# Second attention: a longer look-ahead for the query-side scores and row maxima, with the maximum transposes and their transfer one slot earlier

A Trainium2 kernel in raw Bass, reviewed for correctness before it was run.

## The reference

~~~python
import numpy as np
import jax
import jax.numpy as jnp
def _softmax(x, axis=-1):
    return jax.nn.softmax(x, axis=axis)
def _gelu(x):
    return jax.nn.gelu(x, approximate=True)
def _silu(x):
    return jax.nn.silu(x)
def _sigmoid(x):
    return jax.nn.sigmoid(x)
def _layernorm(x, axis=-1, eps=1e-05):
    m = jnp.mean(x, axis=axis, keepdims=True)
    v = jnp.var(x, axis=axis, keepdims=True)
    return (x - m) / jnp.sqrt(v + eps)
def _scatter_add(tgt, idx, src, axis=0):
    return tgt.at[idx].add(src)
def _segment_sum(src, seg, n):
    return jax.ops.segment_sum(src, seg, n)
kernel_name = 'mk_xattn_ffn_d2_seqx_r8_b511b6'
def setup_inputs(seed: int=0):
    np.random.seed(seed)
    _w = jnp.asarray
    def _rec_inputs():
        import jax
        import jax.numpy as jnp
        _rk = jax.random.key(seed)
        x = -0.0002928 + 1 * jax.random.normal(jax.random.fold_in(_rk, 1), (4, 256, 128), jnp.float32)
        _lenS = 256 - jax.random.randint(jax.random.fold_in(_rk, 7), (4,), 0, max(1, 256 // 4) + 1, jnp.int32)
        _lenS2 = 512 - jax.random.randint(jax.random.fold_in(_rk, 8), (4,), 0, max(1, 512 // 4) + 1, jnp.int32)
        _ctx_1024P = jax.random.normal(jax.random.fold_in(_rk, 11), (4, 16, 128), jnp.float32)
        _ctx_1024c = jax.random.dirichlet(jax.random.fold_in(_rk, 511), 0.3 * jnp.ones((16,), jnp.float32), (4, 512))
        _ctx_1024t = jnp.einsum('bsk,bkd->bsd', _ctx_1024c, _ctx_1024P)
        _ctx_1024t = _ctx_1024t * jax.lax.rsqrt(jnp.mean(jnp.square(_ctx_1024t)) + 1e-12) * 0.953939
        ctx_1024 = -1.39393e-06 + 0.999914 * (_ctx_1024t + 0.3 * jax.random.normal(jax.random.fold_in(_rk, 611), (4, 512, 128), jnp.float32))
        _validS = jnp.arange(256)[None, :] < _lenS[:, None]
        _validS2 = jnp.arange(512)[None, :] < _lenS2[:, None]
        _causal = jnp.tril(jnp.ones((256, 256), dtype=bool))
        mask_BxSxS2_bf1 = jnp.ones((4, 256, 512), dtype=bool)
        mask_Bx1xSxS2_ik1 = jnp.where(jnp.broadcast_to(_validS2[:, None, None, :], (4, 1, 256, 512)), 1, 0).astype(jnp.int32)
        return (x, ctx_1024, mask_BxSxS2_bf1, mask_Bx1xSxS2_ik1)
    x, ctx_1024, mask_BxSxS2_bf1, mask_Bx1xSxS2_ik1 = _rec_inputs()
    def _L0_xattn_setup():
        import jax, jax.numpy as jnp
        import numpy as np
        DIM = 128
        HEAD_DIM = 64
        NUM_HEADS = DIM // HEAD_DIM
        SCALE = HEAD_DIM ** (-0.5)
        key = jax.random.key(seed)
        k_x, k_ctx, k_wq, k_wkv, k_wo = jax.random.split(key, 5)
        B, N, M = (2, 256, 256)
        x = jax.random.normal(k_x, (B, N, DIM), dtype=jnp.float32)
        context = jax.random.normal(k_ctx, (B, M, DIM), dtype=jnp.float32)
        mask = jnp.ones((B, N, M), dtype=bool)
        s = DIM ** (-0.5)
        Wq = jax.random.normal(k_wq, (DIM, DIM), dtype=jnp.float32) * s
        Wkv = jax.random.normal(k_wkv, (DIM, 2 * DIM), dtype=jnp.float32) * s
        Wo = jax.random.normal(k_wo, (DIM, DIM), dtype=jnp.float32) * s
        return {'x': x, 'context': context, 'mask': mask, 'Wq': Wq, 'Wkv': Wkv, 'Wo': Wo}
    _L0_xattn_all = _L0_xattn_setup()
    _L0_xattn_in = {k: v for k, v in _L0_xattn_all.items() if k in ('Wq', 'Wkv', 'Wo')}
    del _L0_xattn_all
    def _L0_ffn_setup():
        import jax, jax.numpy as jnp
        import numpy as np
        DIM = 128
        def _reference_tuple_inner(x, W_r, W_k, W_v, mu_r, mu_k):
            B, T, C = x.shape
            x_prev = jnp.concatenate([jnp.zeros((B, 1, C), x.dtype), x[:, :-1, :]], axis=1)
            xr = mu_r * x + (1.0 - mu_r) * x_prev
            xk = mu_k * x + (1.0 - mu_k) * x_prev
            r = jax.nn.sigmoid(jnp.einsum('btc,dc->btd', xr, W_r))
            k = jnp.einsum('btc,dc->btd', xk, W_k)
            k_act = jnp.square(jax.nn.relu(k))
            out = r * jnp.einsum('btc,dc->btd', k_act, W_v)
            new_state = x[:, -1, :]
            return (out, new_state)
        key = jax.random.key(seed)
        ks = jax.random.split(key, 6)
        B, T, C = (8, 256, DIM)
        x = jax.random.normal(ks[0], (B, T, C), dtype=jnp.float32)
        s = 1.0 / np.sqrt(C)
        W_r = jax.random.uniform(ks[1], (C, C), jnp.float32, -s, s)
        W_k = jax.random.uniform(ks[2], (C, C), jnp.float32, -s, s)
        W_v = jax.random.uniform(ks[3], (C, C), jnp.float32, -s, s)
        mu_r = jax.random.uniform(ks[4], (C,), jnp.float32)
        mu_k = jax.random.uniform(ks[5], (C,), jnp.float32)
        return {'x': x, 'W_r': W_r, 'W_k': W_k, 'W_v': W_v, 'mu_r': mu_r, 'mu_k': mu_k}
    _L0_ffn_all = _L0_ffn_setup()
    _L0_ffn_in = {k: v for k, v in _L0_ffn_all.items() if k in ('W_r', 'W_k', 'W_v', 'mu_r', 'mu_k')}
    del _L0_ffn_all
    def _L1_xattn_setup():
        import jax, jax.numpy as jnp
        import numpy as np
        import math
        D_MODEL = 128
        NUM_HEADS = 16
        D_K = D_MODEL // NUM_HEADS
        B, S = (2, 256)
        def _split_heads(x):
            b, s, _ = x.shape
            return x.reshape(b, s, NUM_HEADS, D_K).transpose(0, 2, 1, 3)
        key = jax.random.key(seed)
        ks = jax.random.split(key, 13)
        scale = 1.0 / math.sqrt(D_MODEL)
        inp = {'q': jax.random.normal(ks[0], (B, S, D_MODEL), jnp.float32), 'k': jax.random.normal(ks[1], (B, S, D_MODEL), jnp.float32), 'v': jax.random.normal(ks[2], (B, S, D_MODEL), jnp.float32), 'mask': jax.random.randint(ks[3], (B, 1, S, S), 0, 2, jnp.int32), 'wQ_w': jax.random.normal(ks[4], (D_MODEL, D_MODEL), jnp.float32) * scale, 'wQ_b': jax.random.normal(ks[5], (D_MODEL,), jnp.float32) * scale, 'wK_w': jax.random.normal(ks[6], (D_MODEL, D_MODEL), jnp.float32) * scale, 'wK_b': jax.random.normal(ks[7], (D_MODEL,), jnp.float32) * scale, 'wV_w': jax.random.normal(ks[8], (D_MODEL, D_MODEL), jnp.float32) * scale, 'wV_b': jax.random.normal(ks[9], (D_MODEL,), jnp.float32) * scale, 'wO_w': jax.random.normal(ks[10], (D_MODEL, D_MODEL), jnp.float32) * scale, 'wO_b': jax.random.normal(ks[11], (D_MODEL,), jnp.float32) * scale}
        return inp
    _L1_xattn_all = _L1_xattn_setup()
    _L1_xattn_in = {k: v for k, v in _L1_xattn_all.items() if k in ('wQ_w', 'wQ_b', 'wK_w', 'wK_b', 'wV_w', 'wV_b', 'wO_w', 'wO_b')}
    del _L1_xattn_all
    def _L1_ffn_setup():
        import jax, jax.numpy as jnp
        import numpy as np
        S, B, H, I, E = (64, 2, 128, 352, 8)
        key = jax.random.key(seed)
        ks = jax.random.split(key, 5)
        return {'hidden_states': jax.random.normal(ks[0], (S, B, H), dtype=jnp.float32), 'router_w': jax.random.normal(ks[1], (E, H), dtype=jnp.float32) * 0.02, 'gate_w': jax.random.normal(ks[2], (E, I, H), dtype=jnp.float32) * 0.02, 'up_w': jax.random.normal(ks[3], (E, I, H), dtype=jnp.float32) * 0.02, 'down_w': jax.random.normal(ks[4], (E, H, I), dtype=jnp.float32) * 0.02}
    _L1_ffn_all = _L1_ffn_setup()
    _L1_ffn_in = {k: v for k, v in _L1_ffn_all.items() if k in ('router_w', 'gate_w', 'up_w', 'down_w')}
    del _L1_ffn_all
    return {'x': x, 'ctx_1024': ctx_1024, 'mask_BxSxS2_bf1': mask_BxSxS2_bf1, 'mask_Bx1xSxS2_ik1': mask_Bx1xSxS2_ik1, 'L0_xattn_Wq': _L0_xattn_in['Wq'], 'L0_xattn_Wkv': _L0_xattn_in['Wkv'], 'L0_xattn_Wo': _L0_xattn_in['Wo'], 'L0_ffn_W_r': _L0_ffn_in['W_r'], 'L0_ffn_W_k': _L0_ffn_in['W_k'], 'L0_ffn_W_v': _L0_ffn_in['W_v'], 'L0_ffn_mu_r': _L0_ffn_in['mu_r'], 'L0_ffn_mu_k': _L0_ffn_in['mu_k'], 'L1_xattn_wQ_w': _L1_xattn_in['wQ_w'], 'L1_xattn_wQ_b': _L1_xattn_in['wQ_b'], 'L1_xattn_wK_w': _L1_xattn_in['wK_w'], 'L1_xattn_wK_b': _L1_xattn_in['wK_b'], 'L1_xattn_wV_w': _L1_xattn_in['wV_w'], 'L1_xattn_wV_b': _L1_xattn_in['wV_b'], 'L1_xattn_wO_w': _L1_xattn_in['wO_w'], 'L1_xattn_wO_b': _L1_xattn_in['wO_b'], 'L1_ffn_router_w': _L1_ffn_in['router_w'], 'L1_ffn_gate_w': _L1_ffn_in['gate_w'], 'L1_ffn_up_w': _L1_ffn_in['up_w'], 'L1_ffn_down_w': _L1_ffn_in['down_w']}
def reference(x, ctx_1024, mask_BxSxS2_bf1, mask_Bx1xSxS2_ik1, L0_xattn_Wq, L0_xattn_Wkv, L0_xattn_Wo, L0_ffn_W_r, L0_ffn_W_k, L0_ffn_W_v, L0_ffn_mu_r, L0_ffn_mu_k, L1_xattn_wQ_w, L1_xattn_wQ_b, L1_xattn_wK_w, L1_xattn_wK_b, L1_xattn_wV_w, L1_xattn_wV_b, L1_xattn_wO_w, L1_xattn_wO_b, L1_ffn_router_w, L1_ffn_gate_w, L1_ffn_up_w, L1_ffn_down_w):
    import jax
    import jax.numpy as jnp
    def _L0_xattn_ref(x, context, mask, Wq, Wkv, Wo):
        import jax, jax.numpy as jnp
        import numpy as np
        DIM = 128
        HEAD_DIM = 64
        NUM_HEADS = DIM // HEAD_DIM
        SCALE = HEAD_DIM ** (-0.5)
        B, N, C = x.shape
        M = context.shape[1]
        H, D = (NUM_HEADS, HEAD_DIM)
        q = (x @ Wq).reshape(B, N, H, D).transpose(0, 2, 1, 3)
        kv = (context @ Wkv).reshape(B, M, 2, H, D).transpose(2, 0, 3, 1, 4)
        k, v = (kv[0], kv[1])
        attn = jnp.einsum('bhnd,bhmd->bhnm', q, k) * SCALE
        attn = jnp.where(mask[:, None, :, :], attn, -jnp.inf)
        attn = jax.nn.softmax(attn, axis=-1)
        out = jnp.einsum('bhnm,bhmd->bhnd', attn, v)
        out = out.transpose(0, 2, 1, 3).reshape(B, N, C)
        return out @ Wo
    def _L0_ffn_ref(x, W_r, W_k, W_v, mu_r, mu_k):
        import jax, jax.numpy as jnp
        import numpy as np
        DIM = 128
        def _reference_tuple_inner(x, W_r, W_k, W_v, mu_r, mu_k):
            B, T, C = x.shape
            x_prev = jnp.concatenate([jnp.zeros((B, 1, C), x.dtype), x[:, :-1, :]], axis=1)
            xr = mu_r * x + (1.0 - mu_r) * x_prev
            xk = mu_k * x + (1.0 - mu_k) * x_prev
            r = jax.nn.sigmoid(jnp.einsum('btc,dc->btd', xr, W_r))
            k = jnp.einsum('btc,dc->btd', xk, W_k)
            k_act = jnp.square(jax.nn.relu(k))
            out = r * jnp.einsum('btc,dc->btd', k_act, W_v)
            new_state = x[:, -1, :]
            return (out, new_state)
        return _reference_tuple_inner(x, W_r, W_k, W_v, mu_r, mu_k)[0]
    def _L1_xattn_ref(q, k, v, mask, wQ_w, wQ_b, wK_w, wK_b, wV_w, wV_b, wO_w, wO_b):
        import jax, jax.numpy as jnp
        import numpy as np
        import math
        D_MODEL = 128
        NUM_HEADS = 16
        D_K = D_MODEL // NUM_HEADS
        B, S = (2, 256)
        def _split_heads(x):
            b, s, _ = x.shape
            return x.reshape(b, s, NUM_HEADS, D_K).transpose(0, 2, 1, 3)
        qh = _split_heads(q @ wQ_w.T + wQ_b)
        kh = _split_heads(k @ wK_w.T + wK_b)
        vh = _split_heads(v @ wV_w.T + wV_b)
        scores = jnp.einsum('bhsd,bhtd->bhst', qh, kh) / math.sqrt(D_K)
        scores = jnp.where(mask == 0, jnp.float32(-1000000000.0), scores)
        attn = jax.nn.softmax(scores, axis=-1)
        out = jnp.einsum('bhst,bhtd->bhsd', attn, vh)
        out = out.transpose(0, 2, 1, 3).reshape(q.shape[0], -1, D_MODEL)
        return out @ wO_w.T + wO_b
    def _L1_ffn_ref(hidden_states, router_w, gate_w, up_w, down_w):
        import jax, jax.numpy as jnp
        import numpy as np
        S, B, H, I, E = (64, 2, 128, 352, 8)
        router_logits = jnp.einsum('sbh,eh->sbe', hidden_states, router_w)
        routing_indices = jnp.argmax(router_logits, axis=-1)
        out = jnp.zeros_like(hidden_states)
        for e in range(E):
            mask = (routing_indices == e)[..., None]
            xe = jnp.where(mask, hidden_states, 0.0)
            g = jnp.einsum('sbh,ih->sbi', xe, gate_w[e])
            u = jnp.einsum('sbh,ih->sbi', xe, up_w[e])
            ye = jnp.einsum('sbi,hi->sbh', jax.nn.silu(g) * u, down_w[e])
            out = out + jnp.where(mask, ye, 0.0)
        return out
    x = x + _L0_xattn_ref(_layernorm(x, axis=-1), ctx_1024, mask_BxSxS2_bf1, L0_xattn_Wq, L0_xattn_Wkv, L0_xattn_Wo)
    x = x + _L0_ffn_ref(_layernorm(x, axis=-1), L0_ffn_W_r, L0_ffn_W_k, L0_ffn_W_v, L0_ffn_mu_r, L0_ffn_mu_k)
    x = x + _L1_xattn_ref(_layernorm(x, axis=-1), ctx_1024, ctx_1024, mask_Bx1xSxS2_ik1, L1_xattn_wQ_w, L1_xattn_wQ_b, L1_xattn_wK_w, L1_xattn_wK_b, L1_xattn_wV_w, L1_xattn_wV_b, L1_xattn_wO_w, L1_xattn_wO_b)
    x = x + _L1_ffn_ref(_layernorm(x, axis=-1), L1_ffn_router_w, L1_ffn_gate_w, L1_ffn_up_w, L1_ffn_down_w)
    return x
_drawn_inputs = setup_inputs
def setup_inputs(seed=0):
    import zlib
    import numpy as np
    out = dict(_drawn_inputs(seed))
    spreads = {}
    factors = {'L0_ffn_W_r': 3.493,
     'L0_ffn_mu_r': 7.997,
     'L1_xattn_wQ_b': 3.136,
     'L1_xattn_wK_b': 8.0,
     'L1_ffn_router_w': 7.82,
     'L1_ffn_gate_w': 7.367,
     'L1_ffn_up_w': 7.352,
     'L1_ffn_down_w': 7.365}
    for name, (base, spread) in spreads.items():
        noise = np.random.default_rng([zlib.crc32(name.encode()), seed]).standard_normal(out[name].shape)
        drawn = base * np.exp(spread * noise) if base else spread * noise
        out[name] = jnp.asarray(drawn.astype(out[name].dtype))
    for name, factor in factors.items():
        out[name] = (out[name] * factor).astype(out[name].dtype)
    return out
~~~

## The kernel before

This version passed the check below.

Parts that the change does not touch are left out, as marked.

~~~python
import concourse.bass as bass
from concourse import mybir
from contextlib import ExitStack
F32 = mybir.dt.float32
BF16 = mybir.dt.bfloat16
I32 = mybir.dt.int32
U32 = mybir.dt.uint32
ALU = mybir.AluOpType
ACT = mybir.ActivationFunctionType
AX_X = mybir.AxisListType.X
P = 128
B, SQ, SK, D = 4, 256, 512, 128
QT, KT = SQ // P, SK // P
TILES = B * QT
TOK = B * SQ
H0, D0 = 2, 64
H1, D1 = 16, 8
SPLIT = 3
ROWS = SPLIT * SPLIT * D1
GH = 4
GROUPS = H1 // GH
UNITS = B * GROUPS
MROWS = 2 * GH
R = MROWS + ROWS
E, I = 8, 352
ITILES = [(0, 128), (128, 128), (256, 96)]
HALF = P // 2
PHASE_BATCHES = (range(B // 2), range(B // 2, B))
PHASE_TOK = tuple(SQ * len(bs) for bs in PHASE_BATCHES)
PHASE_STEPS = tuple((E + (n - E) // HALF + 1) // 2 for n in PHASE_TOK)
PHASE_AT = (0, PHASE_STEPS[0])
STEPS = sum(PHASE_STEPS)
BIN_HALVES = tuple(n // HALF for n in PHASE_TOK)
BINS_ROWS = tuple(HALF * (E * n + 2 * k - n) for n, k in zip(BIN_HALVES, PHASE_STEPS))
EXPERT = 2 * I + 3 * D
STAGES = 7
STAGES_SOONER = 3
BIG = float(2 ** 32)
EPS = 1e-5
VW = D1 + 1
ROW = 2 * D + 1
NO_TOKEN = 1 << 20
YBUFS = 8
W_SIZES = [("Wq0", 128), ("Wk0", 128), ("Wv0", 128), ("Wo0", 256), ("Wr", 128), ("Wk", 128), ("Wv", 128),
           ("wQ", 128), ("wK", 128), ("wV", 128), ("wO", 128), ("router", E), ("mu_r", 1), ("mu_k", 1),
           ("bQ", 1), ("bK", 1), ("bV", 128), ("bO", 128)]
W_FIRST = 3 * 128
C_SIZES = [("ident", 128), ("tri", 128), ("rank8", 64), ("floor8", 64), ("thresholds", E * BIN_HALVES[0]), ("upto", 64), ("bins", QT * E),
           ("ids", TILES), ("row0", PHASE_STEPS[0]), ("slot_tile", 2 * PHASE_STEPS[0] * E)]
C_FIRST = 128
def columns(sizes):
    at, out = 0, {}
    for name, n in sizes:
        out[name] = (at, at + n)
        at += n
    return out, at
WCOL, WTOT = columns(W_SIZES)
CCOL, CTOT = columns(C_SIZES)
N0 = B * H0 * QT
SLOTS = N0 + 2
PLACE = {name: "A" for name in ("lnT", "q", "PV", "l2T", "rr", "vv", "l3T", "wO", "nT", "lg")}
PLACE |= {name: "M" for name in ("k0_", "wo", "kk", "fm", "oT", "pos", "Q")}
PLACE |= {name: "T" for name in ("v0_", "K", "V")}
MOVED = {}
AHEAD = 2
EARLY_AT = {"Q": 13, "parts": 13, "n0": -7, "q": -5, "k0_": -5, "PV": 5, "kk": 9, "wo": 6, "s2": 6, "n2": 7, "fm": 8, "n3": 12, "l2T": 8}
LATE_AT = {"k2": 9, "V": 4, "l3T": 12, "s0": -8, "rr": 9, "lnT": -6, "v0_": 2, "vv": 11, "s3": 11, "K": 3}
def beside0(offsets, extra):
    out = {u: list(extra.get(u, ())) for u in range(SLOTS)}
    for name, at in offsets.items():
        for b in range(AHEAD if at < 0 else 0, B):
            if 0 <= 4 * b + at < SLOTS:
                out[4 * b + at].append((name, b))
    return out
EARLY0 = beside0(EARLY_AT, {2: [("mix", 0)]})
LATE0 = beside0(LATE_AT, {5: [("c1k", 0)], 7: [("c1", 0)], 9: [("c1k", 1)], 10: [("c1", 1)], 13: [("c1k", 2), ("c1", 2)],
                          14: [("c1k", 3), ("c1", 3)]})
FIRST_Q = {15: (0, 4), 16: (4, 8), 17: (8, 12)}
LEAD = 6
BINS_FILLED_AT = {(2, 0): 0, (8, 0): 1}
BESIDE1 = {
    (0, 0): [("wo", 3)], (0, 1): [("s2", 3)], (0, 2): [("vv", 2)],
    (1, 0): [("s3", 2), ("n2", 3)], (1, 1): [("n3", 2)], (1, 2): [("l3T", 2)], (1, 3): [("l2T", 3)],
    (2, 1): [("Q", 2)], (2, 2): [("rr", 3)],
    (3, 0): [("parts", 2)], (3, 1): [("kk", 3)],
    (4, 0): [("k2", 3)], (4, 1): [("fm", 3)], (4, 2): [("vv", 3)],
    (5, 0): [("s3", 3)], (5, 1): [("oT", 0), ("n3", 3)], (5, 2): [("l3T", 3)], (5, 3): [("wO", 0)],
    (6, 0): [("s4", 0)], (6, 1): [("Q", 3)],
    (7, 0): [("n4", 0)], (7, 1): [("parts", 3)], (7, 2): [("nT", 0)], (7, 3): [("lg", 0)], (8, 0): [("hot", 0)], (8, 1): [("pos", 0)],
    (9, 1): [("oT", 1)], (9, 2): [("wO", 1)], (10, 0): [("s4", 1)], (11, 0): [("n4", 1)], (11, 2): [("nT", 1)],
    (11, 3): [("lg", 1)], (12, 0): [("hot", 1)], (12, 1): [("pos", 1)],
    (13, 1): [("oT", 2)], (13, 2): [("wO", 2)], (13, 3): [("s4", 2)], (14, 0): [("n4", 2)], (14, 2): [("nT", 2), ("tabA", 0), ("tabB", 0)],
    (14, 3): [("lg", 2)], (15, 0): [("hot", 2)], (15, 1): [("pos", 2)],
}
BESIDE2 = {(0, 0): [("oT", 3)], (0, 2): [("wO", 3), ("s4", 3)], (1, 0): [("n4", 3)], (1, 2): [("nT", 3)], (2, 0): [("lg", 3), ("hot", 3)],
           (2, 2): [("pos", 3)], (3, 0): [("tabA", 1)], (3, 2): [("tabB", 1)]}
ROWS_SOONER = PHASE_STEPS[0]
ROWS_IN_AT = {4: (8, 9), 5: (10,), 6: (11, 12), 7: (13,), 8: (14,), 9: (15,)}
def experts_parts():
    return [(s, part) for s in range(-2, STEPS + 1) for part in range(3)]
def phase_of(b):
    return b // len(PHASE_BATCHES[0])
def scores_at(u):
    return (u + 4, u + 5) if u % 2 == 0 and u + 4 < N0 else ()
def jobs_in_order():
    jobs = [("lnT0", "A"), ("k0_0", "M"), ("q0", "A")] + [(f"S{v}", f"S{v}") for v in range(4)]
    jobs += [("lnT1", "A"), ("k0_1", "M"), ("q1", "A")]
    for u in range(SLOTS):
        jobs += [(f"S{v}", f"S{v % 4}") for v in scores_at(u)]
        jobs += [(f"{n}{b}", PLACE[n]) for n, b in EARLY0[u] if n in PLACE]
        if u < N0:
            jobs.append((f"T{u}", f"T{u % 2}"))
        jobs += [(f"{n}{b}", PLACE[n].replace("T", f"T{(u + 1) % 2}")) for n, b in LATE0[u] if n in PLACE]
        jobs += [(f"QS{n}", f"S{n % 4}") for n in range(*FIRST_Q.get(u, (0, 0)))]
    jobs.append(("X0", "M"))
    for u in range(UNITS):
        for j in range(GH):
            if j == 0 and u >= 1:
                jobs.append((f"W{u - 1}", "A"))
            if j == 2 and u + 1 < UNITS:
                jobs.append((f"X{u + 1}", "M"))
            if j == 3 and u >= 1:
                jobs.append((f"O{u - 1}", "M"))
            jobs += [(f"{n}{b}", MOVED.get((n, b), PLACE[n])) for n, b in BESIDE1.get((u, j), []) if n in PLACE]
    jobs += [(f"W{UNITS - 1}", "A"), (f"O{UNITS - 1}", "M")]
    for at in experts_parts():
        jobs += [(f"{n}{b}", "M") for n, b in BESIDE2.get(at, []) if n in PLACE]
    return jobs
def placed(jobs):
    used, out = {}, {}
    for name, at in jobs:
        out[name] = (at, used.get(at, 0))
        used[at] = used.get(at, 0) + 1
    return out, used
JOBS, JOBS_AT = placed(jobs_in_order())
def norms_in_order():
    out = [("s0", 0), ("s0", 1)]
    for u in range(SLOTS):
        out += [n for n in EARLY0[u] + LATE0[u] if n[0] in ("s0", "s2", "s3")]
    for w in range(UNITS):
        for j in range(GH):
            out += [n for n in BESIDE1.get((w, j), []) if n[0] in ("s2", "s3", "s4")]
    return out + [n for at in experts_parts() for n in BESIDE2.get(at, []) if n[0] == "s4"]
NORM = {name: k + 1 for k, name in enumerate(norms_in_order())}
SCALED_BY_POOL = {("n3", 2), ("n2", 3), ("n3", 3), ("n4", 0), ("n4", 1), ("n4", 2)}
NORM_OF = {"n0": "s0", "n2": "s2", "n3": "s3", "n4": "s4"}
def build(nc, x_d, ctxT_d, m0_d, m1_d, m1k_d, w_d, moe_d, c_d, sel_d, out_d):
    scrK = nc.dram_tensor("k_parts_dram", (B, SPLIT, P, SK), BF16, kind="Internal").ap()
    scrQ = nc.dram_tensor("q_parts_dram", (B, SPLIT, P, SQ), BF16, kind="Internal").ap()
    bins_d = [nc.dram_tensor(f"binned{ph}_dram", (n, ROW), F32, kind="Internal").ap() for ph, n in enumerate(BINS_ROWS)]
    with ExitStack() as ctx:
        def sb(name, shape, dt=F32):
            return ctx.enter_context(nc.sbuf_tensor(name, shape, dt))[:]
        def sem(name):
            return ctx.enter_context(nc.semaphore(name))
        ps = ctx.enter_context(nc.psum_tensor("banks", [P, 8, 512], F32))[:]
        PLACES = {f"S{k}": ps[:, k, :] for k in range(4)} | {f"T{k}": ps[:, 4 + k, :] for k in range(2)}
        PLACES |= {"A": ps[:, 6, :], "M": ps[:, 7, :]}
        k_raw = sb("k_region", [P, 16384])
        q_raw = sb("q_region", [P, 8192])
        p_raw = sb("p_region", [P, 8192])
        c_raw = sb("ctx_region", [P, 2048])
        m0b = sb("mask0_bias", [P, TILES * SK], BF16)
        m1b = sb("mask1_bias", [P, TILES, SK], BF16)
        m1kb = sb("mask1_bias_by_key", [P, B * KT, SQ], BF16)
        v1 = sb("values1", [P, B * KT, H1, VW])
        junk = sb("scores_unused", [P, 2, SK], BF16)
        row = sb("token_rows", [P, TILES, ROW])
        lnT = sb("normed_T", [P, TOK])
        w = sb("weights", [P, WTOT])
        cst = sb("constants", [P, CTOT])
        identB = sb("ident_bf", [P, P], BF16)
        onesB = sb("ones_bf", [P, P], BF16)
        triB = sb("tri_bf", [P, P], BF16)
        binsB = sb("bins_bf", [P, QT * E], BF16)
        mixed = sb("mixed_weights", [P, 4, P])
        ln2T = sb("normed2_T", [P, SQ + 1])
        kact = sb("key_act", [P, SQ])
        gate = sb("gate", [P, QT, D])
        fq = sb("some_key", [P, 2, SQ])
        ln3T = sb("normed3_T", [P, SQ])
        q_rest = sb("q_split_rest", [P, SQ])
        q_parts = sb("q_split_parts", [P, SPLIT, SQ], BF16)
        stats = sb("ln_stats", [P, TILES, 6])
        mv = sb("ln_mean_var", [P, TILES, 2])
        rstd = sb("ln_rstd", [P, TILES])
        veps = sb("ln_var_eps", [P, TILES])
        mhalf = sb("minus_half", [P, TILES])
        omu = sb("one_minus_mu", [P, 2])
        mn0 = sb("min0", [P, N0])
        den0 = sb("sum0", [P, N0])
        rd0 = sb("inv_sum0", [P, N0])
        mx1 = sb("max1", [P, 2, QT, GH])
        nm1 = sb("neg_max1_parts", [P, 2, QT, 2, GH], BF16)
        nmrow = sb("neg_max1_rows", [MROWS, 2, SQ], BF16)
        rden = sb("inv_sum1", [P, 2, QT, GH])
        def W(name):
            return w[:, WCOL[name][0]:WCOL[name][1]]
        def C(name):
            return cst[:, CCOL[name][0]:CCOL[name][1]]
        def x(t):
            return row[:, t, D:2 * D]
        def ln(t):
            return row[:, t, 0:D]
# ... lines 205 to 294 left out
        def _(sp):
# ... lines 296 to 369 left out
            whose(0, range(STAGES_SOONER, PHASE_STEPS[0]))
            sp.wait_ge(st_ready, UNITS * GH)
            for s in range(STAGES_SOONER, PHASE_STEPS[0]):
                weights_in(s)
# ... lines 374 to 494 left out
        def _(act):
# ... lines 496 to 519 left out
                if kind == "l2T":
                    arrived(act, job)
                    act.wait_ge(row0_set, 1)
                    emptied(a.activation(ln2T[:, 1:SQ + 1], half(job), ACT.Copy), job)
                if kind == "PV":
                    arrived(act, job)
                    emptied(a.activation(lnT[:, tokens(b)], half(job), ACT.Copy), job)
                if kind == "kk":
                    arrived(act, job)
                    if b >= 1:
                        arrived(act, f"vv{b - 1}")
                    emptied(a.activation(kact, half(job), ACT.Relu), job)
                if kind == "rr":
                    arrived(act, job)
                    emptied(a.activation(gate, half(job).rearrange("p (t c) -> p t c", t=QT), ACT.Tanh, scale=0.5), job)
                if kind == "l3T":
                    arrived(act, job)
                    emptied(a.activation(ln3T, half(job), ACT.Copy), job)
                if kind == "oT":
                    arrived(act, job)
                    emptied(a.activation(lnT[:, tokens(b)], half(job), ACT.Copy), job)
                if kind == "nT":
                    arrived(act, job)
                    emptied(a.activation(n3T[:, tokens(b)], half(job), ACT.Copy), job)
            for b in range(B):
                masks_in(b)
            def weights0(u):
                copied(act, f"S{u}")
                a.activation(pr0[:, u % 8, :], pr0[:, u % 8, :], ACT.Exp, bias=mn0[:, u:u + 1], scale=-1.0,
                             accum_out=den0[:, u:u + 1]).then_inc(exp0, 1)
            def weights0_by_key(u):
                b, q, h = u // 4, u // 2 % 2, u % 2
                arrived(act, f"T{u}")
                if b >= 2:
                    arrived(act, f"PV{b - 2}")
                emptied(a.activation(pt0[:, b % 2, h, :, q * P:(q + 1) * P], bank(f"T{u}").rearrange("p (t q) -> p t q", t=KT),
                                     ACT.Copy), f"T{u}")
            for kind in ("lnT", "k0_", "q"):
                beside(kind, 0)
            weights0(0)
            for kind in ("lnT", "k0_", "q"):
                beside(kind, 1)
            for u in range(SLOTS):
                if u + 1 < N0:
                    weights0(u + 1)
                if 0 <= u - 1 < N0:
                    weights0_by_key(u - 1)
                for kind, b in EARLY0[u] + LATE0[u]:
                    beside(kind, b)
            def minus_max_rows(u):
                arrived(act, f"X{u}")
                src = half(f"X{u}")[:, 0:P].bitcast(BF16)[0:MROWS, :]
                if u >= 2:
                    act.wait_ge(rows_in_q, 16 * (u - 1))
                emptied(a.activation(nmrow[:, u % 2, :], src, ACT.Copy), f"X{u}")
            def minus_max_to_heads(u):
                copied(act, f"X{u}")
                act.dma_start(qst[0:MROWS, u * GH * SQ:(u + 1) * GH * SQ].rearrange("p (j q) -> p j q", j=GH),
                              nmrow[:, u % 2, :].unsqueeze(1).broadcast_to([MROWS, GH, SQ])).then_inc(rows_in_q, 16)
            def copy_out(u):
                arrived(act, f"W{u}")
                if u >= 2:
                    arrived(act, f"O{u - 2}")
                emptied(a.activation(osb[:, u % 2, :], half(f"W{u}"), ACT.Copy), f"W{u}")
            def exps(u, j):
                n = 4 * u + j
                act.wait_ge(st_ready, n + 1)
                if j == 0 and u >= 2:
                    arrived(act, f"W{u - 2}")
                c = 2 * (j % 2)
                a.activation(pt[:, u % 2, j, :, :].rearrange("p (c t) q -> p c (t q)", c=2), ps[:, c:c + 2, :],
                             ACT.Exp, scale=float(D1) ** -0.5).then_inc(exp1, 1)
            minus_max_rows(0)
            minus_max_to_heads(0)
            for u in range(UNITS):
                for j in range(GH):
                    if j == 2 and u >= 1:
                        copy_out(u - 1)
                    if (u, j) in BINS_FILLED_AT:
                        ph = BINS_FILLED_AT[u, j]
                        act.wait_ge(blank_set, 2)
                        act.dma_start(bins_d[ph].rearrange("(s p) c -> p s c", p=P),
                                      blank.unsqueeze(1).broadcast_to([P, BINS_ROWS[ph] // P, ROW])).then_inc(bins_blank[ph], 16)
                    exps(u, j)
                    if j == 2 and u + 1 < UNITS:
                        minus_max_rows(u + 1)
                        minus_max_to_heads(u + 1)
                    for kind, b in BESIDE1.get((u, j), []):
                        beside(kind, b)
            def step(s, par, there):
                nxt = par ^ 1
                if there(s + 1):
                    act.wait_ge(gu_ready, s + 2)
                    if s >= 1:
                        act.wait_ge(h_done, s)
                    a.activation(eg[:, nxt, :], ps[:, 4 - 2 * nxt, 0:I], ACT.Tanh, scale=0.5).then_inc(eg_done, 1)
                if there(s + 2):
                    act.wait_ge(gT_ready, s + 3)
                    if s >= 0:
                        act.wait_ge(gu_ready, s + 1)
                    a.activation(ginT[:, par, :], ps[:, 0, 0:P], ACT.Copy).then_inc(gT_copied, 1)
                for kind, b in BESIDE2.get((s, 0), []):
                    beside(kind, b)
                if there(s):
                    act.wait_ge(hT_ready, s + 1)
                    if s >= 2:
                        act.wait_ge(y_ready, s - 1)
                    for n, (c, rows) in enumerate(ITILES):
                        last = a.activation(hT[0:rows, par, n * P:(n + 1) * P], ps[0:rows, 1, n * P:(n + 1) * P], ACT.Copy,
                                            scale=0.5)
                    last.then_inc(hT_copied, 1)
                for kind, b in BESIDE2.get((s, 1), []) + BESIDE2.get((s, 2), []):
                    beside(kind, b)
            pipeline(step, -2, 0)
            copy_out(UNITS - 1)
            pipeline(step, 0)
        @block.vector
        def _(dve):
            v = nc.vector
            steps = [0]
            def chain(ins):
                steps[0] += 1
                ins.then_inc(dve_step, 1)
                dve.wait_ge(dve_step, steps[0])
            def layer_stats(ts):
                for t in ts:
                    last = v.bn_stats(stats[:, t, :], x(t))
                chain(last)
                for t in ts:
                    last = v.bn_aggr(mv[:, t, :], stats[:, t, :])
                chain(last)
                return v.tensor_scalar(veps[:, ts[0]:ts[-1] + 1], mv[:, ts[0]:ts[-1] + 1, 1], EPS, None, ALU.add)
            def layer_scale(what, b, done):
                dve.wait_ge(rstd_ready, NORM[NORM_OF[what], b])
                for t in range(QT * b, QT * (b + 1)):
                    last = v.tensor_scalar(ln(t), x(t), mv[:, t, 0:1], rstd[:, t:t + 1], ALU.subtract, ALU.mult)
                last.then_inc(done, 1)
            def beside(kind, b):
                job = f"{kind}{b}"
                ts = range(QT * b, QT * (b + 1))
                if kind == "s0":
                    dve.wait_ge(x_in[b], 16)
                    layer_stats(ts).then_inc(var_ready, 1)
                if kind == "n0":
                    layer_scale("n0", b, ln0_done)
                if kind == "mix":
                    dve.wait_ge(w_in, 16)
                    chain(v.tensor_scalar(omu[:, :], w[:, WCOL["mu_r"][0]:WCOL["mu_r"][0] + 2], -1.0, 1.0, ALU.mult, ALU.add))
                    for n, (name, mu) in enumerate((("Wk", W("mu_k")), ("Wk", omu[:, 1:2]), ("Wr", W("mu_r")), ("Wr", omu[:, 0:1]))):
                        v.tensor_scalar(mixed[:, n, :], W(name), mu, None, ALU.mult).then_inc(mix_done, 1)
                if kind == "V":
                    arrived(dve, job)
                    emptied(v.tensor_tensor(v1[:, b * KT:(b + 1) * KT, :, 0:D1],
                                            bank(job).rearrange("p (t h d) -> p t h d", t=KT, h=H1),
                                            W("bV").rearrange("p (h d) -> p h d", h=H1).unsqueeze(1).broadcast_to([P, KT, H1, D1]),
                                            ALU.add), job)
                if kind == "wo":
                    dve.wait_ge(exp0, 4 * b + 4)
                    chain(v.reciprocal(rd0[:, 4 * b:4 * b + 4], den0[:, 4 * b:4 * b + 4]))
                    arrived(dve, job)
                    for h in range(H0):
                        for q in range(QT):
                            t, u = QT * b + q, 4 * b + 2 * q + h
                            at = (QT * q + h) * D
                            ins = v.scalar_tensor_tensor(x(t), bank(job)[:, at:at + D], rd0[:, u:u + 1], x(t), ALU.mult, ALU.add)
                        if h == 0:
                            chain(ins)
                    emptied(ins, job)
                    copied(dve, job)
                if kind == "n2" and (kind, b) not in SCALED_BY_POOL:
                    layer_scale("n2", b, ln2_done)
                if kind == "k2":
# ... lines 692 to 702 left out
                if kind in ("s2", "s3", "s4"):
                    layer_stats(ts).then_inc(var_ready, 1)
                if kind == "n3" and (kind, b) not in SCALED_BY_POOL:
                    layer_scale("n3", b, ln3_done)
                if kind == "c1":
# ... lines 708 to 730 left out
                if kind == "wO":
# ... lines 732 to 736 left out
                    copied(dve, job)
                if kind == "n4" and (kind, b) not in SCALED_BY_POOL:
                    layer_scale("n4", b, ln4_done)
                if kind == "hot":
# ... lines 741 to 855 left out
            for u in range(SLOTS):
                if u + 2 < N0:
                    masked_min(u + 2)
                for kind, b in EARLY0[u] + LATE0[u]:
                    beside(kind, b)
                for n in range(*FIRST_Q.get(u, (0, 0))):
                    first_maximum(n)
            def maxima(h):
# ... lines 864 to 866 left out
                for q in range(QT):
                    dve.wait_ge(sq_ready, 2 * (h - LEAD) + q + 1)
                    maximum(u, j, q, ps[:, 4 + q, :]).then_inc(sq_used, 1)
            def normalise(u):
# ... lines 871 to 876 left out
                emptied(v.tensor_tensor(dst, src[:, :, :, 0:D1], rden[:, par, :, :].unsqueeze(3).broadcast_to([P, QT, GH, D1]),
                                        ALU.mult), f"O{u}")
            copied(dve, f"QS{2 * LEAD - 2}")
            copied(dve, f"QS{2 * LEAD - 1}")
            for u in range(UNITS):
                for j in range(GH):
                    h = GH * u + j + LEAD
                    if h < GH * UNITS:
                        maxima(h)
                    if h % GH == GH - 1 and h < GH * UNITS:
                        dve.wait_ge(sq_used, 2 * (h - LEAD + 1))
                        minus_maximum(h // GH)
                    if j == 0 and u >= 2:
                        normalise(u - 2)
                    for kind, b in BESIDE1.get((u, j), []):
                        beside(kind, b)
            normalise(UNITS - 2)
            def step(s, par, there):
                nxt = par ^ 1
# ... lines 896 to 914 left out
            pipeline(step, -2, 0)
            normalise(UNITS - 1)
            pipeline(step, 0)
        @block.tensor
        def _(pe):
# ... lines 920 to 1060 left out
            for u in range(SLOTS):
                for n in scores_at(u):
                    scores0(n)
                for kind, b in EARLY0[u]:
                    beside(kind, b)
                if u < N0:
                    claim(pe, f"T{u}")
                    pe.wait_ge(exp0, u + 1)
                    transposes(f"T{u}", lambda t: pr0[:, u % 8, t * P:(t + 1) * P], KT)
                for kind, b in LATE0[u]:
                    beside(kind, b)
                for n in range(*FIRST_Q.get(u, (0, 0))):
                    if n == 0:
                        batch_in(0)
                    claim(pe, f"QS{n}")
                    filled(score_q(n // 8, n % 8 // 2, n % 2, bank(f"QS{n}")), f"QS{n}")
            def scores_q(h):
                u, j = h // GH, h % GH
                if u % 4 == 0 and j == 0:
                    batch_in(u // 4)
                for q in range(QT):
                    n = 2 * (h - LEAD) + q
                    if n >= 2:
                        pe.wait_ge(sq_used, n - 1)
                    else:
                        copied(pe, ("K", "V")[q] + str(B - 1))
                    score_q(u, j, q, ps[:, 4 + q, :]).then_inc(sq_ready, 1)
            def scores_k(u, j):
                b, n = u // 4, 4 * u + j
                if j == 0:
                    pe.wait_ge(rows_in_q, 16 * (u + 1))
                if u % 4 == 0 and j == 0:
                    pe.wait_ge(m1k_conv, b + 1)
                if n >= 2:
                    pe.wait_ge(exp1, n - 1)
                else:
                    for c in range(2):
                        copied(pe, f"QS{2 * LEAD - 4 + 2 * n + c}")
                first = 2 * (j % 2)
                for c in range(2):
                    for half in range(2):
                        r = slice(64 * half, 64 * (half + 1))
                        o = slice(64 * (half ^ c), 64 * ((half ^ c) + 1))
                        m.matmul(ps[o, first + c, :], identB[r, r], m1kb[r, b * KT + 2 * c:b * KT + 2 * c + 2, :].rearrange("p t q -> p (t q)"),
                                 start=True, stop=False, skip_group_check=True)
                for c in range(2):
                    for t in range(2):
                        k = (u * GH + j) * SK + (2 * c + t) * P
                        last = m.matmul(ps[:, first + c, t * SQ:(t + 1) * SQ], kst[0:R, k:k + P],
                                        qst[0:R, (u * GH + j) * SQ:(u * GH + j + 1) * SQ], start=False, stop=True, skip_group_check=True)
                last.then_inc(st_ready, 1)
            def weigh(u, half_of_keys):
                b = u // 4
                if half_of_keys == 0:
                    claim(pe, f"W{u}")
                    pe.wait_ge(exp1, 4 * (u + 1))
                    if u % 4 == 0:
                        copied(pe, f"V{b}")
                for t in range(2 * half_of_keys, 2 * half_of_keys + 2):
                    for j in range(GH):
                        last = m.matmul(half(f"W{u}")[32 * j:32 * j + VW, :], v1[:, b * KT + t, u % 4 * GH + j, :], pt[:, u % 2, j, t, :],
                                        start=t == 0, stop=t == KT - 1)
                if half_of_keys == 1:
                    filled(last, f"W{u}")
            def turn_max(u):
                claim(pe, f"X{u}")
                pe.wait_ge(negmax1, u + 1)
                out = half(f"X{u}")[:, 0:P].bitcast(BF16)
                for q in range(QT):
                    last = m.transpose(out[0:MROWS, q * P:(q + 1) * P], nm1[:, u % 2, q, :, :].rearrange("p a j -> p (a j)"), identB)
                filled(last, f"X{u}")
            def turn_out(u):
                claim(pe, f"O{u}")
                copied(pe, f"W{u}")
                transposes(f"O{u}", lambda q: osb[:, u % 2, q * P:(q + 1) * P], QT)
            turn_max(0)
            for u in range(UNITS):
                for j in range(GH):
                    if GH * u + j + LEAD < GH * UNITS:
                        scores_q(GH * u + j + LEAD)
                    scores_k(u, j)
                    if j == 0 and u >= 1:
                        weigh(u - 1, 0)
                    if j == 1 and u >= 1:
                        weigh(u - 1, 1)
                    if j == 2 and u + 1 < UNITS:
                        turn_max(u + 1)
                    if j == 3 and u >= 1:
                        turn_out(u - 1)
                    for kind, b in BESIDE1.get((u, j), []):
                        beside(kind, b)
            pe.wait_ge(moe_w_in, 32)
            expert = []
            def load_expert(s):
                ph = s // PHASE_AT[1] if s < STEPS else 1
                ph = min(ph, 1)
                pe.wait_ge(experts_done, ph + 1)
                n = s - PHASE_AT[ph]
                _, r = nc.values_load_multi_w_load_instructions(experts[ph][:, n:n + 1], engines=[pe.engine], min_val=0, max_val=E - 1,
                                                                skip_runtime_bounds_check_because="the table is clamped to it")
                expert.append(r[0])
            def half_weights(s, r, c, n):
                if r == 0:
                    return moe_w[:, bass.ds(expert[s] * EXPERT + c, n)]
                return stage[:, s % STAGES, c:c + n]
            def step(s, par, there):
                nxt = par ^ 1
                if there(s + 1):
                    load_expert(s + 1)
                    pe.wait_ge(gT_copied, s + 2)
                    pe.wait_ge(staged[(s + 1) % STAGES], 16 * ((s + 1) // STAGES + 1))
                    if s >= 1:
                        pe.wait_ge(h_done, s)
                    for k in range(2):
                        first, second = (half_weights(s + 1, r, k * I, I) for r in range(2))
                        m.matmul(ps[0:HALF, 4 + k - 2 * nxt, 0:I], ginT[:, nxt, 0:HALF], first, start=True, stop=True)
                        last = m.matmul(ps[HALF:P, 4 + k - 2 * nxt, 0:I], ginT[:, nxt, HALF:P], second, start=True, stop=True)
                    last.then_inc(gu_ready, 1)
                if there(s + 2):
                    if s >= -1:
                        pe.wait_ge(gT_copied, s + 2)
                    pe.wait_ge(gin_in[s + 2], 16)
                    m.transpose(ps[:, 0, 0:P], gin[:, s + 2, 0:D], ident)\
                        .then_inc(gT_ready, 1)
                for kind, b in BESIDE2.get((s, 0), []):
                    beside(kind, b)
                if there(s):
                    pe.wait_ge(h_done, s + 1)
                    if s >= 1:
                        pe.wait_ge(hT_copied, s)
                    for n, (c, rows) in enumerate(ITILES):
                        last = m.transpose(ps[0:rows, 1, n * P:(n + 1) * P], hh[:, par, c:c + rows], ident)
                    last.then_inc(hT_ready, 1)
                for kind, b in BESIDE2.get((s, 1), []):
                    beside(kind, b)
                if there(s - 1):
                    pe.wait_ge(hT_copied, s)
                    if s >= 2:
                        pe.wait_ge(y_copied, s - 1)
                    for n, (_, rows) in enumerate(ITILES):
                        first, second = (half_weights(s - 1, r, 2 * I + n * D, D) for r in range(2))
                        c = n * P + HALF
                        m.matmul(ps[0:HALF, 6, 0:P], hT[0:rows, nxt, c - HALF:c], first[0:rows], start=n == 0, stop=n == 2)
                        last = m.matmul(ps[HALF:P, 6, 0:P], hT[0:rows, nxt, c:c + HALF], second[0:rows], start=n == 0, stop=n == 2)
                    last.then_inc(y_ready, 1)
                for kind, b in BESIDE2.get((s, 2), []):
                    beside(kind, b)
            pe.wait_ge(exp1, UNITS * GH - 1)
            pipeline(step, -2, 0)
            weigh(UNITS - 1, 0)
            weigh(UNITS - 1, 1)
            turn_out(UNITS - 1)
            pipeline(step, 0)
def kernel(**inputs):
    import numpy as np
    import concourse.bacc as bacc
    from concourse.bass_utils import run_bass_kernel_spmd
    a = {k: np.asarray(v) for k, v in inputs.items()}
    def by_dim(t):
        return t.reshape(t.shape[0], H1, D1).transpose(0, 2, 1).reshape(t.shape[0], D)
    def col(t):
        return t.reshape(D, 1)
    kv = a["L0_xattn_Wkv"]
    by_head = np.zeros((D, H0, D), np.float32)
    for h in range(H0):
        by_head[D0 * h:D0 * (h + 1), h] = a["L0_xattn_Wo"][D0 * h:D0 * (h + 1)]
    packed = {
        "Wq0": a["L0_xattn_Wq"], "Wk0": kv[:, :D], "Wv0": kv[:, D:], "Wo0": by_head.reshape(D, H0 * D),
        "Wr": a["L0_ffn_W_r"].T, "Wk": a["L0_ffn_W_k"].T, "Wv": a["L0_ffn_W_v"].T,
        "wQ": by_dim(a["L1_xattn_wQ_w"].T), "wK": by_dim(a["L1_xattn_wK_w"].T), "wV": a["L1_xattn_wV_w"].T,
# ... lines 1231 to 1243 left out
    put("rank8", np.tile(E - e, TILES))
    put("floor8", np.tile(0.5 * (e == E - 1), TILES))
    put("thresholds", np.tile(HALF * np.arange(BIN_HALVES[0]), E))
    put("upto", e[None, :] <= e[:, None])
    put("bins", np.tile(PHASE_TOK[0] // P * e, QT))
# ... lines 1249 to 1278 left out
    args = [nc.dram_tensor(k, t.shape, mybir.dt.from_np(t.dtype), kind="ExternalInput").ap() for k, t in arrays.items()]
    out = nc.dram_tensor("out_dram", (TOK, D), F32, kind="ExternalOutput").ap()
# ... lines 1281 to 1284 left out
~~~

## The change

The change lets the pass that finds each head's row maximum run seven heads ahead of the key-side scores instead of six. `FIRST_Q` computes fourteen score tiles before the unit loop, where it used to compute twelve. The fourth maximum of the next unit is then ready at `j == 0`, so its transpose, copy and DMA into `qst` move from `j == 2` to `j == 1`. This gives the DMA one more slot to land before `scores_k` of the next unit waits on `rows_in_q`.

~~~diff
--- before.py
+++ after.py
@@ -74,10 +74,10 @@
     return out
 EARLY0 = beside0(EARLY_AT, {2: [("mix", 0)]})
 LATE0 = beside0(LATE_AT, {5: [("c1k", 0)], 7: [("c1", 0)], 9: [("c1k", 1)], 10: [("c1", 1)], 13: [("c1k", 2), ("c1", 2)],
                           14: [("c1k", 3), ("c1", 3)]})
-FIRST_Q = {15: (0, 4), 16: (4, 8), 17: (8, 12)}
-LEAD = 6
+FIRST_Q = {15: (0, 4), 16: (4, 9), 17: (9, 14)}
+LEAD = 7
 BINS_FILLED_AT = {(2, 0): 0, (8, 0): 1}
 BESIDE1 = {
     (0, 0): [("wo", 3)], (0, 1): [("s2", 3)], (0, 2): [("vv", 2)],
     (1, 0): [("s3", 2), ("n2", 3)], (1, 1): [("n3", 2)], (1, 2): [("l3T", 2)], (1, 3): [("l2T", 3)],
@@ -116,9 +116,9 @@
     for u in range(UNITS):
         for j in range(GH):
             if j == 0 and u >= 1:
                 jobs.append((f"W{u - 1}", "A"))
-            if j == 2 and u + 1 < UNITS:
+            if j == 1 and u + 1 < UNITS:
                 jobs.append((f"X{u + 1}", "M"))
             if j == 3 and u >= 1:
                 jobs.append((f"O{u - 1}", "M"))
             jobs += [(f"{n}{b}", MOVED.get((n, b), PLACE[n])) for n, b in BESIDE1.get((u, j), []) if n in PLACE]
@@ -600,9 +600,9 @@
                         act.wait_ge(blank_set, 2)
                         act.dma_start(bins_d[ph].rearrange("(s p) c -> p s c", p=P),
                                       blank.unsqueeze(1).broadcast_to([P, BINS_ROWS[ph] // P, ROW])).then_inc(bins_blank[ph], 16)
                     exps(u, j)
-                    if j == 2 and u + 1 < UNITS:
+                    if j == 1 and u + 1 < UNITS:
                         minus_max_rows(u + 1)
                         minus_max_to_heads(u + 1)
                     for kind, b in BESIDE1.get((u, j), []):
                         beside(kind, b)
@@ -1142,9 +1142,9 @@
                     if j == 0 and u >= 1:
                         weigh(u - 1, 0)
                     if j == 1 and u >= 1:
                         weigh(u - 1, 1)
-                    if j == 2 and u + 1 < UNITS:
+                    if j == 1 and u + 1 < UNITS:
                         turn_max(u + 1)
                     if j == 3 and u >= 1:
                         turn_out(u - 1)
                     for kind, b in BESIDE1.get((u, j), []):
~~~

## The check

The check is the build for the chip, then a run in the instruction-level simulator with its race detector on. The run must end, and the outputs must be finite and agree with the reference within bounds. The ways it can end:

A. it passes
B. a data race: two accesses to the same memory (SBUF, PSUM or DRAM) that nothing orders, a PSUM bank conflict among them
C. a semaphore race: a wait that different increments can meet, or an increment or clear that is not ordered with a wait and can change what the wait sees
D. deadlock or hang: instructions wait on each other for ever, whether the build finds the cycle, the simulator stops, or the run times out
E. NaN or inf turns up in an output or on the way
F. wrong values: finite, but they differ from the reference by more than the check allows
G. a read of memory that was never written or still holds another tile's data, or an access out of bounds
H. the build refuses the kernel: no space, an operand or instruction that the hardware rules do not allow, or a check of the builder such as low-precision accumulation
I. the chip stops the program with an error

## The review, before the run

**Hand-over of banks S0 to S3 (least trusted).** The early tiles are placed by `(f"QS{n}", f"S{n % 4}")`. DVE reads and empties each one in `first_maximum(n)`. After them `scores_k` takes the same banks by number, `first = 2 * (j % 2)`. Its first two calls are guarded by `copied(pe, f"QS{2 * LEAD - 4 + 2 * n + c}")`.

- With `LEAD = 6`, n = 0 writes banks 0 and 1 and waits for QS8 and QS9, which lie in S0 and S1. n = 1 writes banks 2 and 3 and waits for QS10 and QS11, in S2 and S3. The waits match the banks.
- With `LEAD = 7`, n = 0 still writes banks 0 and 1 but waits for QS10 and QS11, in S2 and S3. The last tenants of S0 and S1 are now QS12 and QS13, and they are waited for only at n = 1.

So the `start=True` mask matmuls of `scores_k(0, 0)` may overwrite banks 0 and 1 while DVE still has to read QS12 and QS13.

**Other edges that might order it.**
- PE's `claim` for QS12 and QS13 proves only that QS8 and QS9 were emptied.
- `turn_max(0)` waits for `negmax1 >= 1`. That maximum needs heads 0 to 3, QS0 to QS7. The code that raises it is left out, but nothing suggests that it follows QS13.
- The claim of X0 concerns bank M, last held by kk2, which ACT empties.
- `scores_q(7)` waits for K3 and V3 in banks 4 and 5.
- `rows_in_q >= 16` follows from X0, ACT's copy and a DMA, not from the later maxima.
- `m1k_conv >= 1` dates from an early slot.
- DVE's `copied(dve, f"QS{2 * LEAD - 2}")` and its twin stop DVE only, not PE.

No edge remains. The DMA behind `rows_in_q` takes about two microseconds, so the reads may often finish first, but that is timing and not order. The Trainium skill's page "PSUM — Partial Sum Buffer" says a TensorE write and a VectorE read of the same bank and quadrant are not arbitrated and must be guarded by semaphore.

**Early tiles.** `FIRST_Q` covers 0 to 13, which is `2 * LEAD`. QS8 in slot 16 needs QS4 emptied. DVE reaches that after slot-16 work whose PE side precedes the QS matmuls. QS13 needs QS9 in slot 17, likewise. No cycle.

**Maxima.** `minus_maximum(u + 1)` falls at h = 4u + 7, now `(u, 0)`. `turn_max(u + 1)` at `(u, 1)` follows it. `sq_used` is 2 after `maxima(7)`, as the wait `2 * (h - LEAD + 1)` asks. `mx1` and `nm1` alternate by unit, and their reuse stays behind `sq_ready` and DVE order.

**Bank M.** The X job moves to `j == 1` in the job list, in PE and in ACT. In all three it precedes the `BESIDE1` entries, so indices and order agree.

**`rows_in_q` and `nmrow`.** The DMA for unit u + 1 is issued after `exps(u, 1)`. That depends on `scores_k(u, 0)`, which waited for `16 * (u + 1)`, so two of these DMAs are never in flight together. The two `nmrow` halves are safe.

**`batch_in`.** Batches 1, 2 and 3 are first needed at `(2, 1)`, `(6, 1)` and `(10, 1)`. `parts` 1, 2 and 3 are scheduled in slot 17, `(3, 0)` and `(7, 1)`, all earlier.

**Banks 4 and 5.** K3 lies in T0 and V3 in T1, matching `("K", "V")[q]`.

**Numerics and shapes.** No shape or dtype changes. A damaged maximum largely cancels in the softmax, so finite values could still agree. An unordered pair found by the detector is likelier than a wrong result.

Chances: A 8%, B 84%, C 2%, D 3%, E 0.5%, F 1.5%, G 0.5%, H 0.3%, I 0.2%.

Forecast: B

## The result

The version failed with a data race.

~~~text
PsumBankConflict: PSUM bank conflict (core 0): PE WRITE(banks) and the earlier DVE READ(banks) both use PSUM bank 0, partitions 0-31, and nothing orders them: the earlier instruction is DVE instruction #176 and engine PE is only synchronized with DVE instructions through #175. Two engines may not access one 2048-byte PSUM bank within the same 32-partition quadrant at the same time, reads included and whether or not their bytes overlap (here partitions 0-127 on DVE and 0-63 on PE): the bank is one single-ported RAM per partition and the hardware does not arbitrate. On trn2 the NEFF runs to completion and NRT reports TRAINIUM_NC_ERROR_TYPE_PSUM_COLLISION (NRT_EXEC_COMPLETED_WITH_ERR, code 1004), a colliding read can return corrupted data and a colliding Activation or DVE write is mostly dropped; measured for every pairing of a PE write, an Activation read or write and a DVE read or write in one block, clean across quadrants and across banks. Order the two with a semaphore wait, or put them on different banks. (neuron-cc's scheduler fences such pairs, in a pass concourse does not run; Tile serializes the accesses to each PSUM bank.)
Prior Instruction I-1523 : DVE TENSOR_TENSOR_REDUCE_ADD_MAX wait:S[place_free_S2]>=7 out=[dt.bfloat16@scores_unused_set:[[1024, 128], [1, 512]], dt.float32@max1_set+10:[[16, 128], [1, 1]]] in=[dt.float32@banks_set:[[4096, 128], [1, 512]], dt.bfloat16@mask1_bias_set:[[4096, 128], [1, 512]], -300000000000000000000000000000000000000, 1] isa_opcode=174 verify=True op_name=TENSOR_TENSOR_REDUCE_ADD_MAX rd1_en=True subdim=0 shape=CustomDveShape.TTSS imm2=0.0 row=2 perf_max=0 stateful=False 
Current Instruction I-2710 :  PE Matmult wait:S[place_free_S3]>=7 out=[dt.float32@banks_set:[[4096, 64], [1, 512]]] in=[dt.bfloat16@mask1_bias_by_key_set:[[4096, 64], [1, 512]], dt.bfloat16@ident_bf_set:[[128, 64], [1, 64]]] start_tensor_calc=True stop_tensor_calc=False tile_size=(64, 64) tile_position=(0, 0) 
~~~

## The repair

A later version passed the same check. Against the failing version:

~~~diff
--- before.py
+++ after.py
@@ -1089,19 +1089,19 @@
                 b, n = u // 4, 4 * u + j
                 if j == 0:
                     pe.wait_ge(rows_in_q, 16 * (u + 1))
                 if u % 4 == 0 and j == 0:
                     pe.wait_ge(m1k_conv, b + 1)
                 if n >= 2:
                     pe.wait_ge(exp1, n - 1)
                 else:
                     for c in range(2):
-                        copied(pe, f"QS{2 * LEAD - 4 + 2 * n + c}")
+                        copied(pe, f"QS{max(k for k in range(2 * LEAD) if k % 4 == 2 * n + c)}")
                 first = 2 * (j % 2)
                 for c in range(2):
                     for half in range(2):
                         r = slice(64 * half, 64 * (half + 1))
                         o = slice(64 * (half ^ c), 64 * ((half ^ c) + 1))
                         m.matmul(ps[o, first + c, :], identB[r, r], m1kb[r, b * KT + 2 * c:b * KT + 2 * c + 2, :].rearrange("p t q -> p (t q)"),
                                  start=True, stop=False, skip_group_check=True)
                 for c in range(2):
                     for t in range(2):
~~~

## Why

**The fault.** The early query-side score tiles live in banks S0 to S3 by number: `jobs += [(f"QS{n}", f"S{n % 4}") for n in range(*FIRST_Q.get(u, (0, 0)))]`. DVE takes each row maximum from them. `scores_k` then takes the same four banks with `first = 2 * (j % 2)`. Its first two calls are guarded by `copied(pe, f"QS{2 * LEAD - 4 + 2 * n + c}")`.

That formula numbers the last four tiles in order. It assumes the first of them lies in bank 0, which holds only when `2 * LEAD` is a multiple of 4.

- `LEAD = 6`: the tiles are QS8 to QS11. Call n = 0 writes banks 0 and 1 and waits for QS8 and QS9, which are there. Call n = 1 matches in the same way.
- `LEAD = 7`: the tiles are QS10 to QS13. Call n = 0 still writes banks 0 and 1, but waits for QS10 and QS11, in S2 and S3. QS12 and QS13, now the last tenants of S0 and S1, are waited for only at n = 1, which writes banks 2 and 3.

**How the message follows.** `N0` is 16, so S3 holds four tiles of the first attention, then QS3, QS7 and QS11. QS11 is the seventh tenant, so the PE instruction's `S[place_free_S3]>=7` is the wait for QS11. Its output covers 64 partitions of bank 0 with `ident_bf_set` and `mask1_bias_by_key_set` as inputs. That is the first mask matmul of `scores_k(0, 0)`, with c = 0 and half = 0.

The earlier DVE instruction writes `max1_set+10`. In `mx1`, shaped `[P, 2, QT, GH]`, offset 10 is parity 1, q 0, j 2. QS12 has unit 12 // 8 = 1, j = 4 // 2 = 2 and q = 0, so this is the maximum of QS12, read from bank 0. "PE is only synchronized with DVE instructions through #175" fits: PE has waited for QS11, one tile before. The detector therefore reports a PE write against a DVE read that nothing orders.

**The repair.** It is one line: `copied(pe, f"QS{max(k for k in range(2 * LEAD) if k % 4 == 2 * n + c)}")`. It picks the last early tile whose bank is the one about to be written. With `LEAD = 7` it gives QS12 and QS13 at n = 0, then QS10 and QS11 at n = 1. With `LEAD = 6` it gives 8, 9, 10, 11, as before.

PE now waits until DVE has emptied the very bank it overwrites, so this is a cure and does not merely quiet the detector. The repaired version passed.

The other lines of the change stayed as they were: `FIRST_Q`, `LEAD = 7`, and the move of X, `turn_max` and `minus_max_rows` to `j == 1`. The passing run clears them as far as this check goes.

**What is not settled.** By the same arithmetic bank 1 and QS13 were unordered too, but the run reported bank 0 first. DVE's own wait on `place_free_S2` comes from lines left out; it has no part in the fault. The runs do not show whether the two accesses would overlap in time.

## On a chip

Yes, if the two accesses meet in time: the skill page "PSUM — Partial Sum Buffer" and the tool message say the hardware does not arbitrate, a colliding read can return wrong data, and the run ends with status 1004. Without an overlap there is no collision, though a matmul that ran wholly first would have replaced the scores before DVE took their maximum. No chip run is shown, so how often either would happen is unknown.

## The review in hindsight

The review named the fault, the line and the case. The deciding step was to put `LEAD = 6` and `LEAD = 7` into the wait formula and set each tile's bank, `n % 4`, beside the bank that `scores_k` writes: "n = 0 still writes banks 0 and 1 but waits for QS10 and QS11, in S2 and S3." It then went through the other edges into PE, including the claims, `negmax1`, `rows_in_q` and `m1k_conv`, and found none that covers the reads of QS12 and QS13. The detector reported exactly QS12 in bank 0.

One remark stood on thin ground: "A damaged maximum largely cancels in the softmax". That holds only while the exponent stays in range; a maximum taken too low was not worked out. The forecast did not depend on it.

## What to carry to other kernels

When a look-ahead or depth constant changes, recompute every wait whose index is derived from it, and check that the tile waited for is the last tenant of the bank about to be overwritten. A formula that takes the last tiles of a series in rotating banks, one for each bank, and pairs them in order with the banks from bank 0 is right only while the series length is a multiple of the number of banks. An index derived from the bank, as the last tenant with that remainder, does not rest on that, though the series must still be long enough to have a tenant in each bank. In PSUM, a write by one engine needs an ordering edge after every earlier read of the same bank and quadrant by another engine; the time that an unrelated DMA takes in between is not an edge.
